# A change to a kernel

A Trainium2 kernel in raw Bass for eight cores. Each change is traced through the code before it is run; then its result is given, and at the end why.

## The inputs

The reference program's inputs, by name, type and shape, before any split over the cores:

~~~text
x: float32 [8, 224, 512]
ctx_1024: float32 [8, 750, 512]
L0_attn_Wq: float32 [512, 512]
L0_attn_Wkv_short: float32 [512, 1024]
L0_attn_Wkv_long: float32 [512, 1024]
L0_attn_Wo: float32 [512, 512]
L0_attn_mix_weight: float32 []
L0_attn_decay_factor: float32 []
L0_xattn_Wq: float32 [512, 512]
L0_xattn_Wkv: float32 [1024, 512]
L0_xattn_Wo: float32 [512, 512]
L0_ffn_router_w: float32 [512, 4]
L0_ffn_router_b: float32 [4]
L0_ffn_wq: float32 [4, 512, 512]
L0_ffn_bq: float32 [4, 512]
L0_ffn_wk: float32 [4, 512, 512]
L0_ffn_bk: float32 [4, 512]
L0_ffn_wv: float32 [4, 512, 512]
L0_ffn_bv: float32 [4, 512]
L0_ffn_wo: float32 [4, 512, 512]
L0_ffn_bo: float32 [4, 512]
~~~

## The kernel

This version passes the check below. Parts that the changes do not touch are left out, as marked.

~~~python
from contextlib import ExitStack
import concourse.bass as bass
from concourse import mybir
ALU = mybir.AluOpType
ACT = mybir.ActivationFunctionType
AX = mybir.AxisListType
F32 = mybir.dt.float32
F32R = mybir.dt.float32r
CORES, L, D, H, E, C = 8, 224, 512, 16, 4, 750
HD = D // H
T = L // 2
QT = L // T
KC = D // 128
M = KC
R = 128 // HD
# ... lines 16 to 22 left out
NST = 2
NPV = 2
SPLIT_ROWS = 3 * HD
DMA = 16
class BankRing:
    def __init__(self, tiles, order, new_sem, name):
        self.tiles, self.at = tiles, {job: i for i, job in enumerate(order)}
# ... lines 30 to 43 left out
class Chain:
    def __init__(self, eng, sem):
        self.eng, self.sem, self.k = eng, sem, 0
    def add(self, ins):
# ... lines 48 to 65 left out
class Stage:
    def __init__(self, name, new_sem, passes, key_tiles, key_size, scale, slots, score_jobs, max_row, rows):
        self.passes, self.kt, self.ks, self.scale, self.slots = passes, key_tiles, key_size, scale, slots
        self.score_jobs, self.max_row, self.rows = score_jobs, max_row, rows
        self.tiles = passes * R * key_tiles
        self.pv_uses = 1 + passes * R
        def s(what):
            return new_sem(f"{name}_{what}")
        self.loaded = s("loaded")
        self.normed = s("normed")
        self.high_ready = s("high_ready")
        self.stack_ready = [s(f"stack_ready{r}") for r in range(R)]
        self.score_ready = s("score_ready")
        self.score_read = s("score_read")
        self.max_turned = s("max_turned")
        self.max_in_stack = s("max_in_stack")
        self.st_ready = s("st_ready")
        self.exp_done = s("exp_done")
        self.p_used = s("p_used")
        self.pv_free = s("pv_free")
        self.dve_chain = s("dve_chain")
        self.o_ready = s("o_ready")
# ... lines 88 to 91 left out
    for job in jobs:
# ... lines 93 to 97 left out
        for j, job in enumerate(jobs):
# ... lines 99 to 111 left out
        mm = pe.matmul(o, a, b, start=(i == 0), stop=(i == len(products) - 1))
    return mm
def pe_channels(pe, ring, job, j, w, xnt, tiles=range(2), half_way=None):
    for c in tiles:
# ... lines 116 to 118 left out
        mm = pe_products(pe, ring.bank(job)[:, c * L:(c + 1) * L],
                         [([part[:, k, m * 128:(m + 1) * 128] for part in w], [part[:, k, :] for part in xnt])
                          for k in range(KC)], half_way if c == 0 else None)
        if c == 1:
            mm.then_inc(ring.ready, 1)
def pe_values(pe, ring, job, t, w, src, size):
    take_bank(pe, ring, job)
    pe_products(pe, ring.bank(job)[0:size, :],
                [([part[:, k, t * size:(t + 1) * size] for part in src], [part[:, k, :] for part in w])
                 for k in range(KC)]).then_inc(ring.ready, 1)
# ... lines 129 to 131 left out
def pe_take_scores(pe, g, n, k):
    if k == 0:
        pe.wait_ge(g.exp_done, n * g.tiles + NST)
    elif k >= NST:
        pe.wait_ge(g.score_read, n * g.score_jobs + (k - NST + 1))
def pe_scores(pe, g, st, n, p, r, j, q_stack, k_stack, rows, decay):
    job = (p * R + r) * (M // 2) + j
    pe_take_scores(pe, g, n, job)
    for a in range(2):
        for q in range(QT):
            o = st[job % NST][0:T, a, q * L:(q + 1) * L]
            mm = pe.matmul(o, q_stack[0:rows, r, 2 * j + a, q * T:(q + 1) * T], k_stack[0:rows, r, 2 * j + a, :],
# ... lines 144 to 147 left out
def pe_turn_maxima(pe, g, n, pv, neg_max, ident):
    pe.wait_ge(g.score_read, (n + 1) * g.score_jobs)
    pe.wait_ge(g.pv_free, n * g.pv_uses + 1)
    for p in range(g.passes):
        for q in range(QT):
            mm = pe.transpose(pv[0][0:H, p * L + q * T:p * L + (q + 1) * T], neg_max[:, p, q, :], ident[0:T, 0:T])
    mm.then_inc(g.max_turned, 1)
def pe_value_products(pe, g, bank, r, t, ones, v, p, with_sums=True):
    for sums in range(1 + with_sums):
        for m in range(M):
            head = R * m + r
            left = ones[0:g.ks, :] if sums else v[0:g.ks, t, head * HD:(head + 1) * HD]
# ... lines 160 to 166 stand in the diff
        if i >= NST:
            fill(i - NST)
        pe.wait_ge(g.exp_done, n * g.tiles + (i + 1))
        if i < g.tiles:
            p, r, t = tiles[i]
            for m in range(M):
                o = st[i % NST][0:g.ks, m // 2, (m % 2) * L:(m % 2 + 1) * L]
                mm = pe.matmul(o, k_stacks[p][0:g.rows[p], r, m, t * g.ks:(t + 1) * g.ks],
                               q_stack[0:g.rows[p], r, m, :], start=True, stop=not decays[p])
# ... lines 176 to 187 stand in the diff
    for r in range(R):
        group_done(q, r)
        mm = pe.matmul(ring.bank(job)[0:T, 0:D // 2], o[:, r, q * T:(q + 1) * T], w[:, r, columns(h)],
                       start=(r == 0), stop=(r == R - 1))
# ... lines 192 to 204 left out
    return slice(h * (D // 2), (h + 1) * (D // 2))
def halves_of_rows():
    return [slice(q, q + 1) for q in range(QT)]
def act_transposed(act, ring, job, j, xnt):
# ... lines 209 to 220 stand in the diff
        c.normalised += 1
        dve.bn_aggr(c.mean_var[:, q, :], c.stats[:, q, 0:groups, :].rearrange("p g s -> p (g s)")
                    ).then_inc(c.root_in, 1)
    veps, root, inv, rstd, step = (t[:, rows] for t in (c.veps, c.root, c.inv, c.rstd, c.step))
    dve.wait_ge(c.root_in, c.normalised)
    chain.add(dve.tensor_scalar(veps, c.mean_var[:, rows, 1], EPS, None, ALU.add))
    dve.wait_ge(c.root_out, c.normalised)
    chain.link(dve.reciprocal(inv, root))
    for q in range(rows.start, rows.stop):
        chain.add(dve.scalar_tensor_tensor(out=c.step[:, q:q + 1], in0=c.inv[:, q:q + 1], scalar=c.veps[:, q:q + 1],
                                           in1=c.inv[:, q:q + 1], op0=ALU.mult, op1=ALU.mult))
    chain.wait()
    chain.link(dve.tensor_scalar(step, step, -0.5, 1.5, ALU.mult, ALU.add))
# ... lines 234 to 238 left out
def dve_maxima(dve, g, st, n, p, r, j, neg_max):
    job = (p * R + r) * (M // 2) + j
    dve.wait_ge(g.score_ready, n * g.score_jobs + (job + 1))
    dve.tensor_reduce(neg_max[:, p, :, M * r + 2 * j:M * r + 2 * j + 2], st[job % NST][0:T, :, 0:2 * L]
                      .rearrange("p a (q n) -> p q a n", q=QT), AX.X, ALU.max, negate=True
                      ).then_inc(g.score_read, 1)
def dve_max_rows(dve, g, n, pv, max_row):
    dve.wait_ge(g.max_turned, n + 1)
    dve.tensor_copy(max_row[:, 0:g.passes, :].rearrange("h p n -> h (p n)"), pv[0][0:H, 0:g.passes * L]
                    ).then_inc(g.pv_free, 1)
def dve_residual(dve, normed, chain, ring, stage, c):
    for q, rows in enumerate(halves_of_rows()):
        for h in range(2):
            job, part = f"{stage}.out{2 * q + h}", c.x_sb[:, q, columns(h)]
            wait_done(dve, ring, job)
            dve.tensor_tensor(part, part, ring.bank(job)[0:T, 0:D // 2], ALU.add).then_inc(ring.freed(job), 1)
            wait_read(dve, ring, job)
            chain.add(dve.bn_stats(c.stats[:, q, h, :], part))
# ... lines 257 to 263 stand in the diff
            group = p * R + r
# ... lines 265 to 270 stand in the diff
                                     in1=bank[:, 0:L], op0=ALU.mult, op1=ALU.mult).then_inc(g.pv_free, 1)
            dve.wait_ge(g.pv_free, 3 + group)
            if p:
                o_chain.link(dve.tensor_tensor(o, o, weighted[:], ALU.add))
def dve_norm_split(dve, g, n, chain, o_chain, pv, recip, weighted, o_split, ahead_of):
    for r in range(R):
        bank = pv[r % NPV]
        ahead_of(r)
        dve.wait_ge(g.p_used, n * g.tiles + ((r + 1) * g.kt + g.slots))
        spans = [slice(0, L)] if r < R - 1 else [slice(q * T, (q + 1) * T) for q in range(QT)]
        for span in spans:
            high, low = o_split[:, 0, r, span], o_split[:, 1, r, span]
            chain.link(dve.reciprocal(recip[:, span], bank[:, L:2 * L][:, span]))
            dve.tensor_tensor(high, recip[:, span], bank[:, span], ALU.mult)
            product = dve.tensor_tensor(weighted[:, span], recip[:, span], bank[:, span], ALU.mult)
# ... lines 286 to 290 left out
            o_chain.link(dve.tensor_tensor(low, weighted[:, span], high.bitcast(F32), ALU.subtract))
def load_max_rows(eng, g, n, q_stack, max_row):
    eng.wait_ge(g.pv_free, n * g.pv_uses + 2)
    for p in range(g.passes):
        row = g.max_row + p
        eng.dma_start(q_stack[row:row + 1, :, :, :].rearrange("o r m n -> o (r m) n").bitcast(F32),
                      max_row[:, p, :].bitcast(F32)).then_inc(g.max_in_stack, DMA)
def load_stack(eng, ready, r, stack, high, low, high_blocks, low_block):
    src = slice(HD * r, HD * (r + 1))
    for block in high_blocks:
        eng.dma_start(stack[HD * block:HD * (block + 1), r, :, :].bitcast(F32), high[src, :, :].bitcast(F32)
                      ).then_inc(ready, DMA)
    eng.dma_start(stack[HD * low_block:HD * (low_block + 1), r, :, :].bitcast(F32), low[src, :, :].bitcast(F32)
# ... lines 304 to 315 left out
class Common:
    def __init__(self, nc, ctx):
        def sb(name, shape, dt=F32):
            return ctx.enter_context(nc.sbuf_tensor(name, shape, dt))
        self.bank_pair = ctx.enter_context(nc.psum_tensor("bank", [128, NA, 512], F32))
        self.bank = [self.bank_pair[:, i, :] for i in range(NA)]
        self.st_all = ctx.enter_context(nc.psum_tensor("st", [128, 2 * NST, 512], F32))
        self.st = [self.st_all[:, 2 * i:2 * i + 2, :] for i in range(NST)]
        self.pv = [ctx.enter_context(nc.psum_tensor(f"pv{i}", [128, 512], F32)) for i in range(NPV)]
# ... lines 325 to 338 left out
        self.router_w, self.router_bias = sb("router_w", [128, KC, E]), sb("router_bias", [T, E])
# ... lines 340 to 342 left out
        self.new_sem = lambda name: ctx.enter_context(nc.semaphore(name))
# ... lines 344 to 346 left out
        self.ones = sb("ones", [128, HD])
# ... lines 348 to 350 left out
        with ExitStack() as raw_scope:
            self.w = raw_scope.enter_context(nc.sbuf_tensor("w", [128, 5, KC, D], F32))
        self.w_split = sb("w_split", [128, 5, KC, D], F32R)
        self.raw_loaded = [ctx.enter_context(nc.semaphore(f"raw_loaded{i}")) for i in range(RAWS)]
        with ExitStack() as first_scope:
            self.w_first = [first_scope.enter_context(nc.sbuf_tensor(f"w_first_{half}", [128, KC, D], F32R))
                            for half in ("high", "low")]
def attentions(nc, c, x_in, a_weights, mix, decay, dist_in, ident_in, ctx_in, x_weights, cos_in, sin_in, rot_in,
               e_weights, router_w, router_b, value_bias):
    with ExitStack() as ctx:
        def sb(name, shape, dt=F32, scope=ctx):
            return scope.enter_context(nc.sbuf_tensor(name, shape, dt))
        new_sem = c.new_sem
        def outs(stage):
            return [f"{stage}.out{i}" for i in range(2 * QT)]
        names_a = ("q", "ks", "kl")
        split_a = [f"a.{name}{j}" for name in names_a for j in range(2)]
        values_a = [f"a.{name}{q}" for name in ("vs", "vl") for q in range(QT)]
        along_scores = ["x.k0", "x.k1", "x.rk0", "x.k2", "x.rk1", "x.k3", "x.rk2", "x.k4"]
        at_turn = ["x.rk3", "x.k5"]
        along_tiles = {0: ["x.rk4", "x.k6"], 2: ["x.rk5", "x.k7"], 4: ["x.rk6"], 6: ["x.rk7"]}
# ... lines 372 to 374 left out
        order = (["a.xnt0", "a.xnt1"] + split_a + values_a + along_scores + at_turn
                 + [job for jobs in along_tiles.values() for job in jobs] + at_join + outs("a") + at_norm
                 + ["x.xnt0", "x.xnt1"] + queries_x + ["x.rq0", "x.rq1"] + at_stack
                 + along_x + ["x.max0"] + outs("x"))
        turned = [job for job in order if job[:3] in ("x.r",) or job[2] == "r"]
# ... lines 380 to 386 stand in the diff
        x_loaded = [new_sem(f"a_x_loaded{q}") for q in range(QT)]
        knobs_loaded, dist_loaded = new_sem("a_knobs_loaded"), new_sem("a_dist_loaded")
        a_w_loaded = {name: new_sem(f"a_w_loaded_{name}") for name in ("q", "ks", "vs", "kl", "vl", "out")}
        x_w_loaded = {name: new_sem(f"x_w_loaded_{name}") for name in ("q", "k", "v", "out")}
        ctx_loaded = new_sem("x_ctx_loaded")
# ... lines 392 to 403 left out
        summed = new_sem("x_summed")
# ... lines 405 to 410 left out
        with ExitStack() as raw_scope:
            ctx_raw = sb("x_ctx", [128, KC, C], F32, raw_scope)
        ctx_low = sb("x_ctx_low", [128, KC, C], F32R)
        with ExitStack() as bias_scope:
            dist, distances = sb("a_dist", [T, QT, L], F32, bias_scope), sb("a_distances", [T, QT, L], F32R, bias_scope)
        q_raw, diagonal, rot = sb("x_q_raw", [128, M, L]), sb("a_diagonal", [T, T], F32R), sb("x_rot", [128, 128])
        q_stack = sb("q_stack", [128, R, M, L], F32R)
        o_sb = sb("o", [128, R, L])
        xnt_rot = sb("xnt_rot", [128, KC * L])
        xnt = xnt_rot[:].rearrange("p (k n) -> p k n", k=KC)
        sin_part = xnt_rot[:].rearrange("p (s n) -> p s n", s=2)
        recip, weighted = sb("recip", [128, L]), sb("weighted", [128, L])
# ... lines 423 to 425 left out
        knobs, alpha = sb("a_knobs", [128, 2]), sb("a_alpha", [128, 2])
        slope, slope_high, is_flat = sb("a_slope", [128, 1]), sb("a_slope_high", [128, 1], F32R), sb("a_is_flat", [128, 1])
        key_scale, exp_scale = sb("a_key_scale", [128, 1]), sb("a_exp_scale", [128, 1])
        with ExitStack() as early_scope:
            w_halves = [[sb(f"a_w_{half}{i}", [128, KC, D], F32R, early_scope) for half in ("high", "low")]
# ... lines 431 to 437 stand in the diff
            high = {name: sb(f"a_{name}_high", [128, M, L], F32R, self_scope) for name in names_a}
# ... lines 439 to 444 stand in the diff
        k_stack = sb("x_k_stack", [128, R, M, C], F32R)
        a_w = {name: w[:, i, :, :] for i, name in enumerate(("q", "ks", "kl", "out"))} | {
            name: w_values[name][:] for name in w_values}
        x_w = {name: w[:, i, :, :] for name, i in (("k", 4), ("q", 0), ("v", 1), ("out", 2))}
        x_high, x_low = ({name: c.w_split[:, i, :, :] for name, i in places}
                         for places in ((("k", 2), ("v", 4)), (("k", 4), ("v", 1))))
        split_weights = ["ks", "kl", "vs", "vl"]
        a_w_parts = {name: w_halves[i % 2] for i, name in enumerate(split_weights)}
        split_behind = {None: "ks", "a.q1": "kl", "a.ks1": "vs", "a.kl1": "vl"}
        decays = [(diagonal, distances), None]
# ... lines 455 to 458 left out
        p_x, pair_space = spaces[:x.slots], spaces[x.slots:x.slots + 2]
        x_pairs = x.tiles // 2 - 1
        def rotated(job):
            j = int(job[-1])
            if job[3] == "q":
                part = slice(2 * j, 2 * j + 2)
                cos_j, sin_j = (t[:, 0:L].unsqueeze(1).broadcast_to([128, 2, L]) for t in (cos, sin))
                return q_raw[:, part, :], q_high[:, part, :], cos_j, sin_j, 2 * L
# ... lines 467 to 472 left out
        def steps_of(job):
            return [(job, k) for k in range(1 if job[2] == "r" else KC)]
        def spread(jobs, places):
            steps = [step for job in jobs for step in steps_of(job)]
            return [steps[i * len(steps) // places:(i + 1) * len(steps) // places] for i in range(places)]
        beside_a = spread(along_scores, jobs_a)
# ... lines 479 to 483 left out
        for i in range(R * group_tiles):
            x_order.append(("tile", i))
            left = jobs_x - first_mixed
            jobs = [("job", first_mixed + k) for k in range(i * left // mixed_tiles, (i + 1) * left // mixed_tiles)
# ... lines 488 to 490 left out
            issued = first_mixed + min(i + 1, mixed_tiles) * left // mixed_tiles
# ... lines 492 to 496 left out
        spare = NST
        def job_slot(k):
            return k % NST if k < first_mixed else (spare if (k - first_mixed) % 2 else NST - 1)
# ... lines 500 to 507 left out
        def _(sp):
# ... lines 509 to 531 left out
            for r in range(R):
                load_stack(sp, a.stack_ready[r], r, q_stack, high["q"], low["q"], *Q_BLOCKS)
                load_stack(sp, a.stack_ready[r], r, k_stacks[0], high["ks"], low["ks"], *K_BLOCKS)
            sp.wait_ge(long_ready[R - 1], DMA * long_loads)
            load(a_w["out"], a_weights["out"], a_w_loaded["out"])
            load_max_rows(sp, a, 0, q_stack, max_row)
# ... lines 538 to 543 left out
            sp.wait_ge(a.p_used, a.tiles + a.slots)
# ... lines 545 to 547 left out
            sp.wait_ge(low_ready, len(context_keys))
# ... lines 549 to 551 left out
            for r in range(R):
                load_stack(sp, x.stack_ready[r], r, q_stack, q_high, q_raw, *Q_BLOCKS)
            for r in range(R):
# ... lines 555 to 558 left out
                sp.dma_start(q_stack[x.max_row:x.max_row + 1, r, :, :].bitcast(F32),
# ... lines 560 to 564 left out
        def _(pool):
            pool.memset(c.eps[:], EPS).then_inc(c.eps_set, 1)
            pool.memset(c.nothing[:], 0.0).then_inc(c.nothing_set, 1)
            pool.memset(c.ones[:], 1.0).then_inc(constants_set, 1)
            pool.memset(one_row[:], 1.0).then_inc(constants_set, 1)
            pool.wait_ge(constants_set, 2)
            pool.memset(k_stacks[1][SPLIT_ROWS:SPLIT_ROWS + 1, :, :, :].bitcast(F32), 0.0
# ... lines 572 to 574 left out
            for r in range(R):
                load_stack(pool, long_ready[r], r, k_stacks[1], high["kl"], low["kl"], *K_BLOCKS)
# ... lines 577 to 580 left out
                pool.tensor_tensor(raw, raw, cos_j, ALU.mult).then_inc(cos_ready, 1)
            def split_sum(job):
                raw, high_part, _, _, _ = rotated(job)
                done = turned.index(job) + 1
                pool.wait_ge(summed, done)
# ... lines 586 to 597 stand in the diff
            for job in turned_queries:
                cosines(job)
            for k in range(x_pairs):
                pool.wait_ge(x.exp_done, 2 * (2 * k + 2))
                if k >= len(pair_space):
                    pool.wait_ge(pair_summed, k - len(pair_space) + 1)
                pool.tensor_tensor(pair_space[k % len(pair_space)][0:CK], p_x[2 * k % x.slots][0:CK],
                                   p_x[(2 * k + 1) % x.slots][0:CK], ALU.add).then_inc(pair_added, 1)
        @block.scalar
        def _(act):
            act.sem_inc(a.exp_done, NST)
            def evacuate(job):
# ... lines 610 to 615 left out
                if stage == "a" and what in names_a:
                    if what == "ks":
                        act.wait_ge(bias_ready, 1)
                    act.activation(high[what][:, 2 * j:2 * j + 2, :].rearrange("p c n -> p (c n)"),
                                   bank[:, 0:2 * L], ACT.Identity,
                                   scale=key_scale[:, 0:1] if what == "ks" else 1.0).then_inc(a.high_ready, 1)
                    return
                if stage == "a":
                    to, source = vs[what == "vl"][:, j, :], bank[0:T, :]
                elif what == "v":
                    to, source = v[:, j, :], bank[0:CK, :]
                elif what == "q":
                    to, source = q_raw[:, 2 * j:2 * j + 2, :].rearrange("p c n -> p (c n)"), bank[:, 0:2 * L]
# ... lines 629 to 646 left out
            def round_context(tiles):
                for k in tiles:
                    act.copy(ctx_high[:, k, :], ctx_raw[:, k, :]).then_inc(ctx_rounded, 1)
            for job in split_a:
                evacuate(job)
                round_behind(job)
                if job == "a.kl0":
                    act.wait_ge(x_w_loaded["k"], DMA)
                    act.wait_ge(a_w_split, split_weights.index("kl") + 1)
# ... lines 656 to 666 left out
            act.activation(alpha[:, 0:1], knobs[:, 0:1], ACT.Exp, scale=-1.0).then_inc(mix_in, 1)
            evacuate_all(along_scores + at_turn)
            def behind_exps(i):
                evacuate_all(along_tiles.get(i - NST, ()))
                k, rest = divmod(i - 7, 2)
# ... lines 672 to 679 stand in the diff
            evacuate_all(at_norm)
            act.wait_ge(summed, len(context_keys))
            evacuate_all(["x.xnt0", "x.xnt1"] + queries_x)
            for job in turned_queries:
                raw, high_part, _, _, _ = rotated(job)
                act.wait_ge(summed, turned.index(job) + 1)
# ... lines 686 to 689 left out
            for i in range(x.tiles):
                act.wait_ge(x.p_used, i + 1)
                if 0 <= (i - x.slots) // 2 < x_pairs:
                    act.wait_ge(pair_added, (i - x.slots) // 2 + 1)
                p_banks, st_banks = (p_x[i % x.slots][0:CK].rearrange("p (a b) n -> p a (b n)", a=2),
                                     c.st[tile_slot(i)][0:CK, :, 0:2 * L])
                if i < mixed_tiles:
                    for h in range(2):
                        act.wait_ge(x.st_ready, 2 * i + h + 1)
                        act.activation(p_banks[:, h, :], st_banks[:, h, :], ACT.Exp, scale=x.scale
                                       ).then_inc(x.exp_done, 1)
                else:
                    act.wait_ge(x.st_ready, 2 * (i + 1))
                    act.activation(p_banks, st_banks, ACT.Exp, scale=x.scale).then_inc(x.exp_done, 2)
                if i in first_weight_at:
                    k = first_weight_at.index(i)
# ... lines 706 to 709 left out
        def _(dve):
            chain = Chain(dve, a.dve_chain)
            dve.sem_inc(a.pv_free, 1)
            def sin_half(job):
                j = turned.index(job)
                _, _, _, sin_j, size = rotated(job)
                wait_done(dve, ring, job)
                if j >= 2:
                    dve.wait_ge(summed, j - 1)
                dve.tensor_tensor(blocks(sin_part[:, j % 2, 0:size], job), blocks(ring.bank(job)[:, 0:size], job),
                                  sin_j, ALU.mult).then_inc(ring.freed(job), 1)
            def rotate(job):
                j = turned.index(job)
# ... lines 723 to 725 left out
                dve.tensor_tensor(raw, raw, blocks(sin_part[:, j % 2, 0:size], job), ALU.add).then_inc(summed, 1)
# ... lines 727 to 731 left out
            for q in range(QT):
                dve.wait_ge(x_loaded[q], DMA)
                chain.add(dve.bn_stats(c.stats[:, q, 0, :], c.x_sb[:, q, :]))
# ... lines 735 to 737 left out
            def prepare_bias():
# ... lines 739 to 747 left out
                chain.link(dve.tensor_copy(key_scale[:], exp_scale[:]))
                chain.link(dve.reciprocal(exp_scale[:], key_scale[:]))
                dve.tensor_scalar(exp_scale[:], exp_scale[:], a.scale, None, ALU.mult).then_inc(bias_ready, 1)
# ... lines 751 to 755 left out
            def split_behind_job(job):
                if job in split_behind:
                    name = split_behind[job]
                    high_part, low_part = a_w_parts[name]
                    dve.wait_ge(a_w_rounded, split_weights.index(name) + 1)
# ... lines 761 to 766 left out
            for i, job in enumerate(split_a):
                name, part = job[2:-1], slice(2 * int(job[-1]), 2 * int(job[-1]) + 2)
                dve.wait_ge(a.high_ready, i + 1)
                dve.scalar_tensor_tensor(
                    out=low[name][:, part, :].rearrange("p c n -> p (c n)"), in0=ring.bank(job)[:, 0:2 * L],
                    scalar=key_scale[:, 0:1] if name == "ks" else 1.0,
# ... lines 773 to 781 left out
            for k in range(KC):
# ... lines 783 to 785 left out
            fed = [[job for job, _ in steps if job in turned] for steps in beside_a]
            for i in range(jobs_a):
                dve_maxima(dve, a, c.st, 0, i // (R * M // 2), i // (M // 2) % R, i % (M // 2), c.neg_max)
# ... lines 789 to 792 left out
            dve_max_rows(dve, a, 0, c.pv, max_row)
            dve.wait_ge(mix_in, 1)
            chain.link(dve.tensor_scalar(alpha[:, 0:1], alpha[:, 0:1], 1.0, None, ALU.add))
            chain.link(dve.reciprocal(alpha[:, 0:1], alpha[:, 0:1]))
            chain.link(dve.tensor_scalar(alpha[:, 1:2], alpha[:, 0:1], -1.0, 1.0, ALU.mult, ALU.add))
            for job in fed[-2]:
                rotate(job)
            rotate_all(fed[-1] + at_turn)
            def rotations(group):
# ... lines 802 to 808 stand in the diff
            for job in turned_queries:
                rotate(job)
            for i, job in enumerate(turned_queries):
                raw, high_part, _, _, _ = rotated(job)
                dve.wait_ge(q_high_ready, i + 1)
                dve.tensor_tensor(raw, raw, high_part.bitcast(F32), ALU.subtract).then_inc(q_low_ready, 1)
            def invert(group, span):
                if group < R - 1:
                    dve.wait_ge(pair_summed, (group + 1) * group_tiles // 2)
                else:
                    dve.wait_ge(x.p_used, x.tiles + x.slots)
                if group:
                    dve.wait_ge(x.pv_free, group)
                dve.reciprocal(recip[:, span], c.pv[group % NPV][:, L:2 * L][:, span]).then_inc(x.o_ready, 1)
            def divide(group):
                dve.wait_ge(x.o_ready, len(halves) * (group + 1))
                dve.tensor_tensor(o_sb[:, group, :], recip[:], c.pv[group % NPV][:, 0:L], ALU.mult
# ... lines 826 to 852 left out
            for q, half in enumerate(halves):
                invert(R - 1, half)
                dve.wait_ge(x.o_ready, len(halves) * (R - 1) + (q + 1))
                dve.tensor_tensor(o_sb[:, R - 1, half], recip[:, half], c.pv[(R - 1) % NPV][:, half], ALU.mult
# ... lines 857 to 859 left out
        def _(pe):
            pe.sem_inc(a.p_used, a.slots)
            pe.sem_inc(x.p_used, x.slots)
# ... lines 863 to 868 left out
            def step(job, k):
                j, bank = int(job[-1]), ring.bank(job)
                if k == 0:
                    if job == "x.k0":
                        pe.wait_ge(ctx_split, KC)
                        pe.wait_ge(x_w_split["k"], 1)
                    if job == "x.v0":
                        pe.wait_ge(x_w_split["v"], KC)
# ... lines 877 to 889 left out
                elif job[2] == "k":
                    m, part = j // 2, slice((j % 2) * HALF, (j % 2 + 1) * HALF)
                    m, part = j // 2, slice((j % 2) * (C - CHUNK), (j % 2) * (C - CHUNK) + CHUNK)
                    last = k == KC - 1
# ... lines 894 to 896 left out
                else:
                    last = k == KC - 1
# ... lines 899 to 903 left out
            def steps(jobs):
                for job in jobs:
                    for _, k in steps_of(job):
                        step(job, k)
            def idle(bank, products):
                pe_keep_busy(pe, c, bank, products)
            def tokens(g, stage, between, behind):
                pe_transpose(pe, ring, [f"{stage}.xnt{j}" for j in range(2)], g.normed, c.xn, c.ident,
                             lambda: idle(c.pv[0], between))
                idle(c.pv[0], behind)
# ... lines 914 to 918 left out
            for job in split_a:
# ... lines 920 to 923 left out
                else:
                    pe.wait_ge(xnt_split, 1)
                    pe.wait_ge(a_w_split, split_weights.index(name) + 1)
                    pe_channels(pe, ring, job, j, a_w_parts[name], xnt_parts)
            for job in values_a:
                name, j = job[2:-1], int(job[-1])
                pe.wait_ge(a_w_split, split_weights.index(name) + 1)
                pe_values(pe, ring, job, j, a_w_parts[name], xnt_parts, T)
            pe.wait_ge(bias_ready, 3)
            for i in range(jobs_a):
# ... lines 934 to 936 left out
                pe_scores(pe, a, c.st, 0, p, r, j, q_stack, k_stacks[p], SPLIT_ROWS, decays[p])
                for job, k in beside_a[i]:
                    step(job, k)
            pe_turn_maxima(pe, a, 0, c.pv, c.neg_max, c.ident)
# ... lines 941 to 948 stand in the diff
                for h in range(2):
                    pe_output_part(pe, ring, "a", q, h, a_w["out"], o_sb,
                                   lambda q, r: pe.wait_ge(a.o_ready, r + 1))
            steps(at_norm)
            idle(c.pv[0], 3)
# ... lines 954 to 957 left out
            steps(turned_queries + at_stack)
            idle(c.pv[0], 6)
            def score_job(k):
# ... lines 961 to 966 left out
                if job_slot(k) == spare:
                    for job in along_x[-1], "x.max0":
                        wait_read(pe, ring, job)
                    done = [i for what, i in x_order[:x_order.index(("job", k))] if what == "turn" and i]
                    if done:
                        pe.wait_ge(turn_read, done[-1])
                for h in range(2):
                    mm = pe.matmul(job_banks(k)[0:T, h, 0:CHUNK],
                                   q_stack[0:SPLIT_ROWS, r, m, q * T:(q + 1) * T],
                                   k_stack[0:SPLIT_ROWS, r, m, h * (C - CHUNK):h * (C - CHUNK) + CHUNK],
# ... lines 977 to 980 left out
            def turn(r):
# ... lines 982 to 984 left out
                else:
                    issued = [k for what, k in x_order[:x_order.index(("turn", r))] if what == "job"]
# ... lines 987 to 993 left out
            def score_tile(i):
                r, t = divmod(i, group_tiles)
                if i == 0:
                    idle(c.pv[0], 6)
# ... lines 998 to 1001 left out
                elif i == mixed_tiles:
                    pe.wait_ge(x.score_read, slot_user(NST - 1, jobs_x) + 1)
                elif i > mixed_tiles:
                    pe.wait_ge(x.exp_done, 2 * (i - 1))
                for m in range(M):
                    if 0 < i < mixed_tiles and m % 2 == 0:
                        pe.wait_ge(x.exp_done, 2 * (i - 1) + m // 2 + 1)
# ... lines 1009 to 1013 left out
            def value_tile(i):
                r, t = divmod(i, group_tiles)
                pe.wait_ge(x.exp_done, 2 * (i + 1))
# ... lines 1017 to 1067 left out
def experts(nc, c, weights, bq_in, bk_in, bo_in, out):
    with ExitStack() as ctx:
        def sb(name, shape, dt=F32):
            return ctx.enter_context(nc.sbuf_tensor(f"e_{name}", shape, dt))
        def new_sem(name):
            return c.new_sem(f"e_{name}")
# ... lines 1074 to 1076 left out
        slots = 3
        scale = 0.5
# ... lines 1079 to 1103 left out
        st_ready, exp_done, p_used = new_sem("st_ready"), new_sem("exp_done"), new_sem("p_used")
# ... lines 1105 to 1113 left out
        p_sb = sb("p", [128, slots, R, 2, L])
        o_split = sb("o_split", [128, 2, 2, M, L], F32R)
        recip = sb("recip", [128, L])
# ... lines 1117 to 1166 left out
        def _(act):
# ... lines 1168 to 1192 left out
            def exps(e, i):
                n = turns * e + i
                act.wait_ge(st_ready, n + 1)
                if n >= slots:
                    act.wait_ge(p_used, 2 * (n - slots + 1))
                act.activation(p_sb[0:T, n % slots].rearrange("p r a n -> p r (a n)"), c.st_all[0:T, :, 0:2 * L],
                               ACT.Exp, bias=mask[:, e, i % QT:i % QT + 1], scale=scale).then_inc(exp_done, 1)
            for b in range(2):
                act.wait_ge(c.turned, b + 1)
                act.copy(halves_of_banks(xnt[:, 0, :, :])[:, b, :], c.st[0][:, b, 0:2 * L]).then_inc(split_high, 1)
            round_weight(0, 1)
            for b in range(2):
                act.wait_ge(split, b + 1)
                act.copy(halves_of_banks(raw[:])[:, b, :], c.st[0][:, b, 0:2 * L]).then_inc(raw_ready, 1)
# ... lines 1207 to 1248 left out
        def _(dve):
# ... lines 1250 to 1261 left out
            for q in range(QT):
                ins = dve.tensor_tensor(logits[:, :, q:q + 1], c.pv[1][0:T, q * E:(q + 1) * E].unsqueeze(2),
# ... lines 1264 to 1298 left out
            def max_rows(e, pair):
                dve.wait_ge(max_turned, pairs * e + pair + 1)
                dve.tensor_copy(max_row[:, pair, :], c.pv[0][:, 0:L]).then_inc(max_copied, 1)
# ... lines 1302 to 1307 left out
            def add_output(e, q):
# ... lines 1309 to 1312 left out
                dve.scalar_tensor_tensor(out=c.x_sb[:, q, :], in0=ring.bank(job)[0:T, :],
                                         scalar=gate[:, e, q:q + 1], in1=c.x_sb[:, q, :],
                                         op0=ALU.mult, op1=ALU.add).then_inc(ring.freed(job), 1)
            def divide(e, m):
                bank = c.pv[m % NPV]
                high, low = o_split[:, e % 2, 0, m, :], o_split[:, e % 2, 1, m, :]
                pair, a = divmod(m, 2)
                dve.wait_ge(p_used, 2 * (turns * e + QT * (pair + 1) - 1) + a + 1)
# ... lines 1321 to 1325 left out
            def divide_last(k):
# ... lines 1327 to 1329 left out
                dve.wait_ge(p_used, 2 * (turns * last + QT * (pair + 1) - 1) + a + 1)
# ... lines 1331 to 1335 left out
            dve.tensor_copy(gate_rows[:].rearrange("e q n -> e (q n)"), c.pv[1][0:E, 0:L]).then_inc(gates_copied, 1)
# ... lines 1337 to 1364 left out
        def _(pe):
# ... lines 1366 to 1370 left out
            def wait_weight(e, i):
                if (e, i) != (0, 0):
                    pe.wait_ge(w_ready, WEIGHT_ORDER.index((e, i)))
            def do(job):
# ... lines 1375 to 1381 left out
                wait_weight(e, ["q", "k", "v", "out"].index(what))
# ... lines 1383 to 1389 left out
            def scores(e, j):
                pair, q = divmod(j, QT)
                n = turns * e + j
                if j == 0:
# ... lines 1394 to 1397 left out
                    if e:
                        pe.wait_ge(exp_done, n)
                else:
                    pe.wait_ge(score_read, n)
                for a in range(2):
                    m = 2 * pair + a
                    for r in range(R):
                        pe.matmul(c.st_all[0:T, r, a * L:(a + 1) * L],
                                  qk["q"][rows_of(r), e % 2, m, q * T:(q + 1) * T],
                                  qk["k"][rows_of(r), e % 2, m, :], start=(a == 0), stop=False,
                                  skip_group_check=True)
# ... lines 1409 to 1424 left out
            def score_tile(e, i):
# ... lines 1426 to 1430 left out
                else:
                    pe.wait_ge(exp_done, n)
                if t == 0 and pair:
                    pe.wait_ge(max_copied, pairs * (e + 1))
                for a in range(2):
                    m = 2 * pair + a
                    for r in range(R):
                        pe.matmul(c.st_all[0:T, r, a * L:(a + 1) * L],
                                  qk["k"][rows_of(r), e % 2, m, t * T:(t + 1) * T],
                                  qk["q"][rows_of(r), e % 2, m, :], start=(a == 0), stop=False,
                                  skip_group_check=True)
                for a in range(2):
                    for r in range(R):
                        mm = pe.matmul(c.st_all[0:T, r, a * L:(a + 1) * L], picks[rows_of(r), 2 * pair + a, :],
                                       max_row[rows_of(r), pair, :], start=False, stop=True,
                                       skip_group_check=True)
                mm.then_inc(st_ready, 1)
            def value_tile(e, i):
# ... lines 1449 to 1454 left out
                pe.wait_ge(exp_done, n + 1)
                for a in range(2):
                    m = 2 * pair + a
                    g = M * e + m
                    if t == 0 and e == last and pair:
                        pe.wait_ge(last_divided, m - NPV + 1)
                    elif t == 0 and g >= NPV:
                        pe.wait_ge(o_ready, g - NPV + 1)
                    for sums in range(2):
                        for r in range(R):
                            head = R * m + r
                            left = c.ones[0:T, :] if sums else v[:, e % 2, t, head * HD:(head + 1) * HD]
# ... lines 1467 to 1469 left out
                    mm.then_inc(p_used, 1)
# ... lines 1471 to 1566 left out
def kernel(**inputs):
# ... lines 1568 to 1574 left out
        for core in range(CORES):
# ... lines 1576 to 1579 left out
    def get(name):
        return np.asarray(inputs[name])
# ... lines 1582 to 1632 left out
~~~

## The check

Each version is built for the chip and then run in the instruction-level simulator with its race detector on. The run must end, and the outputs must be finite and agree with the reference within bounds. A version can fail by a data race, a semaphore race, a deadlock, NaN or inf, wrong values, a read of memory that it has not written, or a refusal by the build. The simulator fills memory that was never written with NaN and refuses most reads of bytes that still belong to an earlier tile.

## Change 1, to the kernel above

~~~diff
--- before.py
+++ after.py
@@ -160,7 +160,7 @@
             mm = pe.matmul(bank[HD * m:HD * (m + 1), sums * L:(sums + 1) * L], left, p[0:g.ks, m, :],
                            start=(t == 0 and not sums), stop=(t == g.kt - 1), skip_group_check=True)
     mm.then_inc(g.p_used, 1)
-def pe_attend(pe, g, n, st, pv, ones, q_stack, k_stacks, vs, p_sb, decays, fill):
+def pe_attend(pe, g, n, st, pv, ones, q_stack, k_stacks, vs, p_tiles, decays, fill, groups_added, added, summed):
     pe.wait_ge(g.max_in_stack, DMA * g.passes * (n + 1))
     tiles = [(p, r, t) for p in range(g.passes) for r in range(R) for t in range(g.kt)]
     for i in range(g.tiles + NST):
@@ -176,12 +176,22 @@
                 if decays[p]:
                     mm = attention_bias(decays[p], o, pe, t)
             mm.then_inc(g.st_ready, 1)
+        if i >= 2 * NST and i % NST == 0:
+            group = (i - 2 * NST) // g.kt
+            if group < groups_added:
+                pe.wait_ge(added, group + 1)
+                for m in range(M):
+                    mm = pe.matmul(pv[group % NPV][HD * m:HD * (m + 1), L:2 * L], ones[0:g.ks, :],
+                                   p_tiles[(i - 2 * NST) % g.slots][0:g.ks, m, :], start=False, stop=True,
+                                   skip_group_check=True)
+                mm.then_inc(summed, 1)
         if i >= NST:
-            p, r, t = tiles[i - NST]
-            group = p * R + r
+            pas, r, t = tiles[i - NST]
+            group = pas * R + r
             if t == 0:
                 pe.wait_ge(g.pv_free, n * g.pv_uses + max(2, group + 1))
-            pe_value_products(pe, g, pv[group % NPV], r, t, ones, vs[p], p_sb[:, (i - NST) % g.slots, :, :])
+            pe_value_products(pe, g, pv[group % NPV], r, t, ones, vs[pas], p_tiles[(i - NST) % g.slots],
+                              group >= groups_added)
 def pe_output_part(pe, ring, stage, q, h, w, o, group_done):
     job = f"{stage}.out{2 * q + h}"
     take_bank(pe, ring, job)
@@ -209,12 +219,15 @@
     wait_done(act, ring, job)
     act.copy(xnt[:, 2 * j:2 * j + 2, :].rearrange("p c n -> p (c n)"), ring.bank(job)[:, 0:2 * L]
              ).then_inc(ring.freed(job), 1)
-def act_exps(act, g, n, st, p_sb, scale_of, behind):
+def act_exps(act, g, n, st, p, scale_of, behind, groups_added, added, summed):
     for i in range(g.tiles):
         behind(i)
         act.wait_ge(g.st_ready, n * g.tiles + (i + 1))
         act.wait_ge(g.p_used, n * g.tiles + (i + 1))
-        act.activation(p_sb[0:g.ks, i % g.slots, :, :].rearrange("p (a b) n -> p a (b n)", a=2),
+        group = (i - g.slots) // g.kt
+        if 0 <= group < groups_added:
+            act.wait_ge(added if i % g.kt else summed, group + 1)
+        act.activation(p[i % g.slots][0:g.ks].rearrange("p (a b) n -> p a (b n)", a=2),
                        st[i % NST][0:g.ks, :, 0:2 * L], ACT.Exp, scale=scale_of(i)).then_inc(g.exp_done, 1)
 def dve_scale_rows(dve, chain, c, rows, groups):
     for q in range(rows.start, rows.stop):
@@ -257,7 +270,7 @@
         chain.wait()
         dve_scale_rows(dve, chain, c, rows, 2)
         dve_norm_rows(dve, normed, c, rows)
-def dve_norm_groups(dve, g, chain, pv, recip, weighted, o_sb, factors, ahead_of):
+def dve_norm_groups(dve, g, chain, pv, recip, weighted, o_sb, factors, ahead_of, groups_added, summed):
     o_chain = Chain(dve, g.o_ready)
     for p in range(g.passes):
         for r in range(R):
@@ -265,6 +278,8 @@
             bank = pv[group % NPV]
             ahead_of(group)
             dve.wait_ge(g.p_used, (group + 1) * g.kt + g.slots)
+            if group < groups_added:
+                dve.wait_ge(summed, group + 1)
             chain.link(dve.reciprocal(recip[:], bank[:, L:2 * L]))
             o = o_sb[:, r, :]
             dve.scalar_tensor_tensor(out=weighted[:] if p else o, in0=recip[:], scalar=factors[p],
@@ -380,7 +395,7 @@
         context_keys, turned_queries = ([job for job in turned if job[3] == what] for what in "kq")
         ring = BankRing(c.bank, order, new_sem, "ax")
         jobs_a, jobs_x = 2 * R * M // 2, H * QT
-        a = Stage("a", new_sem, 2, QT, T, float(HD) ** -0.5, 3, jobs_a, SPLIT_ROWS, [SPLIT_ROWS + 1, SPLIT_ROWS + 2])
+        a = Stage("a", new_sem, 2, QT, T, float(HD) ** -0.5, 4, jobs_a, SPLIT_ROWS, [SPLIT_ROWS + 1, SPLIT_ROWS + 2])
         x = Stage("x", new_sem, 1, CKT, CK, 1.0, 4, jobs_x, SPLIT_ROWS, [SPLIT_ROWS + 1])
         a_loads, long_loads, x_loads = 6, 3, 6
         long_ready = [new_sem(f"a_long_ready{r}") for r in range(R)]
@@ -431,7 +446,9 @@
                         for i in range(2)]
             xnt_parts = [sb(f"a_xnt_{half}", [128, KC, L], F32R, early_scope) for half in ("high", "low")]
         cos, sin = sb("x_cos", [128, C]), sb("x_sin", [128, C])
-        p_sb = sb("p", [128, a.slots, M, L])
+        p_sb = sb("p", [128, a.slots - 1, M, L])
+        a_groups = a.tiles // a.kt - 1
+        a_added, a_summed = new_sem("a_pair_added"), new_sem("a_pair_summed")
         k_raw, k_high = sb("x_k_raw", [128, M, C]), sb("x_k_high", [128, M, C], F32R)
         with ExitStack() as self_scope:
             w_values = {name: sb(f"a_w_{name}", [128, KC, D], F32, self_scope) for name in ("vs", "vl")}
@@ -439,6 +456,7 @@
             low = {name: sb(f"a_{name}_low", [128, M, L], F32R, self_scope) for name in names_a}
             k_stacks = [sb(f"a_k_stack{p}", [128, R, M, L], F32R, self_scope) for p in range(2)]
             vs = [sb(f"a_v{p}", [T, QT, D], F32, self_scope) for p in range(2)]
+        p_a = [p_sb[:, i, :, :] for i in range(a.slots - 1)] + [low["q"][:].bitcast(F32)]
         ctx_high = sb("x_ctx_high", [128, KC, C], F32R)
         v = sb("x_v", [CK, CKT, D])
         q_high = sb("x_q_high", [128, M, L], F32R)
@@ -586,12 +604,23 @@
                 pool.tensor_copy(high_part, raw).then_inc(x.high_ready, 1)
                 pool.wait_ge(x.high_ready, done)
                 pool.tensor_tensor(raw, raw, high_part.bitcast(F32), ALU.subtract).then_inc(low_ready, 1)
+            def add_pair(group):
+                i = a.kt * group
+                pool.wait_ge(a.exp_done, NST + i + a.kt)
+                pool.wait_ge(a.p_used, a.slots + i + 1)
+                first, second = (p_a[(i + t) % a.slots][0:T] for t in range(a.kt))
+                pool.tensor_tensor(first, first, second, ALU.add).then_inc(a_added, 1)
             cosines(context_keys[0])
             for job, following in zip(context_keys, context_keys[1:] + [None]):
+                left = len(context_keys) - context_keys.index(job)
+                if left <= KC:
+                    add_pair(KC - left)
                 if following:
                     cosines(following)
                 split_sum(job)
             for k in range(KC):
+                if k:
+                    add_pair(KC + k - 1)
                 pool.wait_ge(x_w_rounded["v"], k + 1)
                 pool.tensor_tensor(x_low["v"][:, k, :], x_w["v"][:, k, :], x_high["v"][:, k, :].bitcast(F32),
                                    ALU.subtract).then_inc(x_w_split["v"], 1)
@@ -672,8 +701,8 @@
                 if 0 <= k < KC and not rest:
                     act.wait_ge(x_w_loaded["v"], DMA)
                     act.copy(x_high["v"][:, k, :], x_w["v"][:, k, :]).then_inc(x_w_rounded["v"], 1)
-            act_exps(act, a, 0, c.st, p_sb, lambda i: exp_scale[0:T, 0:1] if i < a.tiles // 2 else a.scale,
-                     behind_exps)
+            act_exps(act, a, 0, c.st, p_a, lambda i: exp_scale[0:T, 0:1] if i < a.tiles // 2 else a.scale,
+                     behind_exps, a_groups, a_added, a_summed)
             evacuate_all(at_join)
             act_roots(act, c, halves_of_rows())
             act.activation(table_fetched[:], c.ident[0:T, 0:1], ACT.Exp)
@@ -802,7 +831,8 @@
                 for tile, jobs in along_tiles.items():
                     if tile // a.kt == group:
                         rotate_all(jobs)
-            dve_norm_groups(dve, a, chain, c.pv, recip, weighted, o_sb, (alpha[:, 0:1], alpha[:, 1:2]), rotations)
+            dve_norm_groups(dve, a, chain, c.pv, recip, weighted, o_sb, (alpha[:, 0:1], alpha[:, 1:2]), rotations,
+                            a_groups, a_summed)
             dve_residual(dve, x.normed, chain, ring, "a", c)
             for job in turned_queries:
                 sin_half(job)
@@ -941,8 +971,8 @@
             steps(at_turn)
             pe.wait_ge(constants_set, 3)
             pe.wait_ge(a_rows_set, 2 * DMA)
-            pe_attend(pe, a, 0, c.st, c.pv, c.ones, q_stack, k_stacks, vs, p_sb, decays,
-                      lambda i: steps(along_tiles.get(i, ())))
+            pe_attend(pe, a, 0, c.st, c.pv, c.ones, q_stack, k_stacks, vs, p_a, decays,
+                      lambda i: steps(along_tiles.get(i, ())), a_groups, a_added, a_summed)
             steps(at_join)
             pe.wait_ge(a_w_loaded["out"], DMA)
             for q in range(QT):
~~~

### Trace

1. Hunks in order.
 - `pe_attend`: `p_sb` becomes a list `p_tiles`. At even `i >= 4` it waits on `added`, runs four ones-matmuls into `pv[group % NPV][..., L:2*L]` and increments `summed`. `p` is renamed `pas`. Value products take `group >= groups_added` as `with_sums`.
 - `act_exps`: adds a wait on `added` or `summed`, and writes list slots.
 - `dve_norm_groups`: waits `summed`.
 - Stage `a`: slots go from 3 to 4.
 - `p_sb` keeps three slots. `a_groups` and two semaphores are new.
 - `p_a` is three `p_sb` slices plus `low["q"]` viewed as F32.
 - Pool: `add_pair`, placed in two loops.
 - The three call sites follow.

2. Numbers. L=224, T=112, QT=kt=2, R=M=4, NST=NPV=2. `a.tiles` = 2·4·2 = 16, so there are 8 groups and `a_groups` = 16/2 − 1 = 7. The initial `p_used` is 4 by `pe.sem_inc(a.p_used, a.slots)`, and the initial `exp_done` is 2. Printed users of the count (`g.slots`, and `a.tiles + a.slots` on SP) read the field, so all move together. Lines 455-458, which build `spaces`, are left out.

3. Does `pe_attend` sum each pair once? `i`=4 gives group 0, `i`=10 gives group 3, `i`=16 gives group 6. `i` stops at 17, so there are seven sums. The slot is `(i-4)%4`: 0, 2, 0, ..., 0, which is tile 2g's slot. Value tiles 2g and 2g+1 are issued at `i`=2g+2 and 2g+3, before the sum at 2g+4. Group 7 gets `with_sums` true, so `range(2)` keeps its old form.

4. Is `start=False` on the sums valid? The first write to each quadrant is `start=(t == 0 and not sums)`, for partitions 32m to 32m+31. By the Trainium skill's PSUM page, that clears the written bits of the whole 2 KiB bank on that quadrant. Value matmuls then set bits only in columns 0..223. Columns 224..447 are clear, so the single sum matmul overwrites. The next start in that bank belongs to group g+2. `skip_group_check=True` is present, and the values are a fp32 sum of two tiles times ones, the same quantity as before.

5. Do banks collide? DVE on group g waits `p_used >= 2(g+1)+4` and `summed >= g+1`, so both column halves are finished. PE starts group g in that bank after `pv_free >= g+1`; with 2 from setup, that is the release of group g−2. The sum for g at `i`=2g+4 writes bank g%2 before DVE may touch it, since DVE waits for that very increment. Group 7 has no `summed` wait, but `p_used` 20 covers its own sums.

6. Slot reuse. Exp 4 (slot 0) waits `p_used` 5 (tile 0 used) and `summed` 1, so Pool's write and PE's reading of the sum are over. Exp 5 (slot 1) waits `p_used` 6 and `added` 1, so Pool's read is over. Exp 15 waits `added` 6: group (15−4)//2 = 5, tile 11, slot 3. Pool's in-place add waits `exp_done >= 2+i+2`, meaning both tiles are written, and `p_used >= 4+i+1`, meaning tile i's product is done. The second tile is only read by Pool, alongside PE's read. Each increment has one engine behind it, beyond the setup amounts.

7. Does `low["q"]` still have a reader at exp 3? Its printed reader is SP's `load_stack(sp, a.stack_ready[r], r, q_stack, high["q"], low["q"], ...)`. Exp 3 waits `st_ready` 4, after every `pe_scores`. The stack wait sits in the left-out lines around 934; scores for each r need that data. `pe_attend` also waits `max_in_stack`, which SP issues after those loads. The ordering rests on `stack_ready`. The tile has shape [128, M, L], the same 3584 bytes as a `p_sb` slot, so the rearrange with `a=2` gives [112, 2, 448]. F32 views of F32R tensors are used elsewhere.

8. Does a later tensor over the same bytes arrive early? With stack allocation inside `self_scope`: `w_values` 16384, `high` 10752, so `low["q"]` is at 27136..30720. Afterwards `ctx_high` is 12000 and, taking CK·CKT=750 as 125·6, `v` is 12288, ending at 24288; `q_high` ends at 27872 and `k_stack` starts there. The early-written `ctx_high` stays away. `q_high` is written by ACT after `summed` for the queries, which DVE issues after `dve_norm_groups` and `p_used` 20. The printed SP order puts `sp.wait_ge(a.p_used, a.tiles + a.slots)` before `low_ready` and the stack loads; the `k_stack` loads themselves are not printed. `k_stack` also covers `vs`, read until the last value tile. The sum at `i`=16 precedes tiles 14 and 15 on PE, whose matmuls complete in order, so 20 covers the new reads.

9. Pool order and deadlock. `context_keys` is rk0..rk7. `left <= 4` holds from index 4, giving `add_pair` 0..3 before `cosines` of rk5, rk6, rk7, none; k=1..3 give 4, 5, 6. Seven adds match seven sums.
 - First: before `add_pair(0)` Pool needs rk4 (PE fill at `i`=2) and the sum for rk3, rotated by DVE before its groups. The add needs exps 0, 1 and tile 0 (PE `i`=2). PE waits for it at `i`=4, after its fill of rk5 and k7. rk4's bank is freed in DVE's `rotations(0)`, ahead of its `summed` wait; k6 is evacuated by ACT in `behind(2)`. Nothing loops back.
 - Middle: PE at `i`=8 waits `added` 3. `add_pair(2)` comes after `cosines(rk6)` (filled at `i`=6) and `split_sum(rk5)`. That needs DVE `rotations(1)`, after group 0, hence `summed` 1 from `i`=4. It closes, and `cosines(rk7)` is behind the add.

10. `split_sum(rk7)` needs DVE past group 2, hence `summed` 3 from `i`=8; PE first waits for `add_pair(4)` at `i`=12. Before `add_pair(5)` Pool needs `x_w_rounded` 2, given by ACT in `behind(9)`; before `add_pair(6)`, 3 from `behind(11)`. ACT reaches exp 14 needing `summed` 6 (PE `i`=14, `added` 6), whose prerequisites are exps 10 and 11 and tile 10. At `i`=16 PE waits `added` 7: exps 12 and 13, and tile 12 used at `i`=14. PE's `exp_done` 17 there needs exp 14, satisfied by `i`=14's sum. The chain always points to earlier work.

11. Legality. Pool's add has SBUF operands only, equal shapes [112, 4, 224], F32. Nothing on Pool touches PSUM. The ones-matmul has K=112, 32 output partitions at 32m and 224 columns within one bank, like the products it replaces. SBUF does not grow. Two more semaphores are needed; the total cannot be formed from the printed lines.

12. Weighing. No step leaves a failure. The riskiest new access is exp 3 writing `low["q"]` after its DMA read, with later owners of those bytes; `stack_ready` ahead of the scores closes the first side and `a.p_used` 20 the second. Unseen `spaces` lines and the exact waits in the rotation helpers are what remains. The expected result is a pass.

Verdict before the run: it passes the check (chance of passing: 87 in 100).

### Result

The version passed the check.

## Why change 1 passed

A near version failed with a data race:

~~~text
RaceCondition: Single-core race (core 0)
READ(a_distances) without proper synchronization with prior op WRITE(x_q_raw) which is Activation instruction #37, but this READ is only synchronized with Activation instructions through #36.
Prior Instruction I-439 : ACT Activation wait:S[a_p_used]>=4 out=[dt.float32@x_q_raw_set:[[896, 112], [1, 896]]] in=[dt.float32@st_set+1024:[[2048, 112], [512, 2], [1, 448]], 0, dt.float32@a_exp_scale_set:[[1, 112], [1, 1]], 0] func=ActivationFunctionType.Exp  update:S[a_exp_done]++1
[cut]
~~~

From that version to this one:

~~~diff
--- before.py
+++ after.py
@@ -448,5 +448,4 @@
         cos, sin = sb("x_cos", [128, C]), sb("x_sin", [128, C])
         p_sb = sb("p", [128, a.slots - 1, M, L])
-        p_a = [p_sb[:, i, :, :] for i in range(a.slots - 1)] + [q_raw[:]]
         a_groups = a.tiles // a.kt - 1
         a_added, a_summed = new_sem("a_pair_added"), new_sem("a_pair_summed")
@@ -458,4 +457,5 @@
             k_stacks = [sb(f"a_k_stack{p}", [128, R, M, L], F32R, self_scope) for p in range(2)]
             vs = [sb(f"a_v{p}", [T, QT, D], F32, self_scope) for p in range(2)]
+        p_a = [p_sb[:, i, :, :] for i in range(a.slots - 1)] + [low["q"][:].bitcast(F32)]
         ctx_high = sb("x_ctx_high", [128, KC, C], F32R)
         v = sb("x_v", [CK, CKT, D])
@@ -613,15 +613,13 @@
             cosines(context_keys[0])
             for job, following in zip(context_keys, context_keys[1:] + [None]):
-                if following == context_keys[-1]:
-                    add_pair(0)
+                left = len(context_keys) - context_keys.index(job)
+                if left <= KC:
+                    add_pair(KC - left)
                 if following:
                     cosines(following)
-                else:
-                    add_pair(1)
                 split_sum(job)
-            for group in range(2, a_groups - KC):
-                add_pair(group)
             for k in range(KC):
-                add_pair(a_groups - KC + k)
+                if k:
+                    add_pair(KC + k - 1)
                 pool.wait_ge(x_w_rounded["v"], k + 1)
                 pool.tensor_tensor(x_low["v"][:, k, :], x_w["v"][:, k, :], x_high["v"][:, k, :].bitcast(F32),
~~~

The risky place is slot 3 of `p_a`, which borrows another tensor's bytes while stage `a` still runs. The code's allocation order decides it: a borrowed tile must have no live reader among the tensors that share its bytes.

The near version used `q_raw[:]`. `dist` and `distances` take 2·224·4 = 1792 bytes each in `bias_scope`. That scope closes just before `q_raw` is allocated, and `q_raw` is 4·224·4 = 3584 bytes, so it covers both. I-439, with `wait:S[a_p_used]>=4`, is exp 3 and writes all 896 floats. The message names a read of `a_distances` that is ordered only through Activation #36, with the write at #37. A likely reader is PE's bias product for tile 4, which waits `exp_done` 5 and so covers exps 0 to 2. Pass 0 uses the distances through tile 7, so ordering alone would not save the values (not run).

This version takes `low["q"][:].bitcast(F32)`. The other lines that differ only move Pool's adds: exp 3 waits for no add, and PE issues tile 4's bias product before its first wait on `added`, so they do not touch this race. Its printed reader is the `load_stack` DMA into `q_stack`. Scores consume that data, and exp 3 waits `st_ready` 4 behind them. The `stack_ready` wait itself is not printed. In the passing kernel `q_raw` is first written by the query evacuations, after the stage `a` exps.

The trace in hindsight. The forecast was right. For this race steps 6 to 8 decided it: slot reuse, the last reader of `low["q"]`, and the later owners of its bytes. Recounted: seven sums at `i` = 4 to 16, slot `(i-4)%4`, and `low["q"]` at 27136 to 30720. Step 7 rested on the unprinted `stack_ready` wait, and step 8 on the guess 125·6 for `v` and on unprinted `k_stack` loads. Step 2 left `spaces` open, and step 11 left the semaphore total open. The pass shows that none of these fails in the simulator or the build; it does not confirm the guessed shape of `v`, and it shows nothing about the chip.

To carry over. When a ring slot is moved onto a borrowed tensor, list every tensor that shares its bytes through a closed allocation scope, and check that the use of each either ends before the first borrowed write or begins after the last borrowed read.
